# A change to a kernel

A Trainium2 kernel in raw Bass. Each change is traced through the code before it is run; then its result is given, and at the end why.

## The inputs

The reference program's inputs, by name, type and shape:

~~~text
x: float32 [4, 256, 256]
ctx_2048: float32 [4, 256, 256]
L0_ffn_gate_w: float32 [64, 256]
L0_ffn_e_bias: float32 [64]
L0_ffn_gate_proj: float32 [64, 176, 256]
L0_ffn_up_proj: float32 [64, 176, 256]
L0_ffn_down_proj: float32 [64, 256, 176]
L0_ffn_shared_gate_w: float32 [352, 256]
L0_ffn_shared_up_w: float32 [352, 256]
L0_ffn_shared_down_w: float32 [256, 352]
~~~

## The kernel

This version passes the check below. Parts that the changes do not touch are left out, as marked.

~~~python
import concourse.bass as bass
from concourse import mybir
from contextlib import ExitStack
def xattn_moe_kernel(
    nc: bass.Bass,
    x: bass.AP,
    ctx_kn: bass.AP,
    gate_kn: bass.AP,
    e_bias: bass.AP,
    w_gu: bass.AP,
    w_down: bass.AP,
    ws_gu: bass.AP,
# ... lines 13 to 16 left out
):
    fp32, bf16, fp16, i32 = mybir.dt.float32, mybir.dt.bfloat16, mybir.dt.float16, mybir.dt.int32
    ALU = mybir.AluOpType
    ACT = mybir.ActivationFunctionType
    X = mybir.AxisListType.X
    P = 128
    T, H = x.shape
    BATCH = ctx_kn.shape[0]
    E = gate_kn.shape[1]
    I = w_down.shape[1]
# ... lines 27 to 32 stand in the diff
    ROW = H + E
    LN_EPS, FP8_MAX, ACT_EPS, W_EPS, SCALE = 1e-5, 448.0, 1e-4, 1e-6, 2.5
    I0, I1 = 96, I - 96
    MAX_SLOTS = (T * TOPK + E * (P - 1)) // P
    R = 4
# ... lines 38 to 43 left out
    with ctx:
        def sb(name, shape, dt=fp32):
            return ctx.enter_context(nc.sbuf_tensor(name, shape, dt))
        def sem(name):
            return ctx.enter_context(nc.semaphore(name))
        ident = sb("ident", [P, P])
        ident_bf = sb("ident_bf", [P, P], bf16)
# ... lines 51 to 54 left out
        tie = sb("tie", [P, NGROUP, NGROUP])
# ... lines 56 to 59 left out
        x_sb = sb("x_sb", [P, C, H])
        c_sb = sb("c_sb", [P, BATCH * KB, H])
        gate_sb = sb("gate_sb", [P, KB, E])
        bias_sb = sb("bias_sb", [P, E])
# ... lines 64 to 66 left out
        stats = sb("stats", [P, C, 6])
        mv = sb("mv", [P, C, 2])
        var_e = sb("var_e", [P, C])
        std = sb("std", [P, C])
        rstd = sb("rstd", [P, C])
        nt = sb("nt", [P, C])
        early = sb("early", [P, 3 * C * H])
        ln = early[:, 0:C * H].rearrange("p (c h) -> p c h", c=C)
        qv = early[:, C * H:2 * C * H]
        qm = early[:, 2 * C * H:3 * C * H]
        xq = sb("xq", [P, C, H], bf16)
        cq = sb("cq", [P, BATCH * KB, H], bf16)
        amax = sb("amax", [P, C * KB])
        qs = sb("qs", [P, C * KB])
        dq = sb("dq", [P, C * KB])
        camax = sb("camax", [P, C * KB])
        cmx = sb("cmx", [16, 1])
        cdiag = sb("cdiag", [16, 16])
# ... lines 85 to 90 stand in the diff
        xfT = sb("xfT", [P, C, KB, P])
        scores = sb("scores", [P, C, E])
        choice = sb("choice", [P, C, E])
        gtop = sb("gtop", [P, C * NGROUP, 8])
        gsc = sb("gsc", [P, C, NGROUP])
        gcmp = sb("gcmp", [P, C, NGROUP, NGROUP])
        geq = sb("geq", [P, C, NGROUP, NGROUP])
        grank = sb("grank", [P, C * NGROUP])
        gmask = sb("gmask", [P, C * NGROUP])
        masked = sb("masked", [P, C, E])
        top8 = sb("top8", [P, C, 8])
        replaced = sb("replaced", [P, C, E])
        mask = sb("mask", [P, C, E])
        mask_bf = sb("mask_bf", [P, C, E], bf16)
# ... lines 105 to 107 left out
        cnt = sb("cnt", [E, 1])
        ntl = sb("ntl", [E, 1])
        ntl_bf = sb("ntl_bf", [E, P], bf16)
        base = sb("base", [P, E])
        cum_col = sb("cum_col", [E, 1])
        pos = sb("pos", [P, C, E])
        pos8 = sb("pos8", [P, C, 8])
        posj = sb("posj", [P, C, 8])
        posp = sb("posp", [P, C, 8])
# ... lines 117 to 123 stand in the diff
        padv = sb("padv", [P, COLS])
        idx_tab = sb("idx_tab", [P, COLS], i32)
        slot_tab = sb("slot_tab", [1, COLS + 1], i32)
        quads_f = sb("quads_f", [1, 2])
        s_silu = sb("s_silu", [P, 2, I])
        s_up = sb("s_up", [P, 2, I])
        s_int = sb("s_int", [P, 2, I])
        s_iT = sb("s_iT", [I0, 2, 2, P])
        s_out = sb("s_out", [P, 2, H])
        fin = sb("fin", [P, C, H])
        gu_ring = sb("gu_ring", [P, R, KB * GU])
        d0_ring = sb("d0_ring", [I0, R, H])
        d1_ring = sb("d1_ring", [I1, R, H])
        rows = sb("rows", [P, R, ROW])
        wcol = sb("wcol", [P, R])
        gidx = sb("gidx", [P, R], i32)
        sidx = sb("sidx", [P, R], i32)
        rT = sb("rT", [P, 2, KB, P])
        silu = sb("silu", [P, 2, I])
        inter = sb("inter", [P, 2, I])
        iT = sb("iT", [I0, 2, 2, P])
        y = sb("y", [P, R, H])
# ... lines 146 to 164 stand in the diff
        acc_in = [sem(f"acc_in{a}") for a in range(2)]
        pool_go = sem("pool_go")
        wcol_ok = sem("wcol_ok")
        gidx_ok, sidx_ok = sem("gidx_ok"), sem("sidx_ok")
        rT_ps, rT_ok, gu_ps, silu_ok, inter_ok, iT_ps, iT_ok, out_ps, y_ok = (
            sem(n) for n in ("rT_ps", "rT_ok", "gu_ps", "silu_ok", "inter_ok", "iT_ps", "iT_ok", "out_ps", "y_ok"))
        acc_ld = [sem(f"acc_ld{c}") for c in range(C)]
        y_sum, done = sem("y_sum"), sem("done")
        block = ctx.enter_context(nc.Block())
        def chunks(dram, cols=None):
            return dram[0:T, 0:(cols or dram.shape[1])].rearrange("(c p) h -> p c h", p=P)
        MADE = 17
        def expert_of(eng, slot):
            return eng.value_load(slot_tab[0:1, bass.ds(slot, 1)], min_val=0, max_val=E - 1)
        def load_gu(eng, e, r):
            eng.dma_start(gu_ring[:, r, :], w_gu[bass.ds(e, 1), :, :].rearrange("a p n -> (a p) n")).then_inc(gu_in[r], 16)
        def load_down(eng, e, r):
            eng.dma_start(d0_ring[:, r, :], w_down[bass.ds(e, 1), 0:I0, :].rearrange("a i h -> (a i) h")).then_inc(d_in[r], 16)
            eng.dma_start(d1_ring[:, r, :], w_down[bass.ds(e, 1), I0:I, :].rearrange("a i h -> (a i) h")).then_inc(d_in[r], 16)
# ... lines 184 to 190 stand in the diff
            pool.indirect_dma_start(
                out=rows[:, r, :], out_offset=None, in_=xfw,
                in_offset=bass.IndirectOffsetOnAxis(ap=gidx[:, r:r + 1], axis=0),
                bounds_check=T + P - 1, oob_is_err=True).then_inc(row_in[r], 16)
        def add_chunk(pool, c):
            pool.wait_ge(sh_outc, c + 1)
            pool.tensor_tensor(fin[:, c, :], s_out[:, c % 2, :], x1[:, c, :], ALU.add).then_inc(sh_fin, 1)
# ... lines 198 to 203 stand in the diff
                act.wait_ge(sh_fin, c - 1)
            act.activation(s_out[:, c % 2, :], OB[c % 2][:, 0:H], ACT.Copy).then_inc(sh_outc, 1)
        def copy_rows(v, e, r, b):
            v.tensor_copy(wcol[:, r:r + 1], rows[:, r, bass.ds(e + H, 1)]).then_inc(wcol_ok, 1)
            v.tensor_copy(rT[:, b, :, :], XT[b][:, 0:H].rearrange("p (k t) -> p k t", k=KB)).then_inc(rT_ok, 1)
        def combine(v, r, count):
            v.wait_ge(silu_ok, count)
            v.wait_ge(wcol_ok, count)
            v.scalar_tensor_tensor(inter[:, r % 2, :], silu[:, r % 2, :], wcol[:, r:r + 1],
                                   GB[r % 2][:, I:GU], ALU.mult, ALU.mult).then_inc(inter_ok, 1)
        def turn(pe, src, b, to):
            pe.transpose(to[0:I0, 0:P], src[:, b, 0:I0], ident[:, :])
# ... lines 216 to 222 stand in the diff
            sp.dma_start(sd0_sb[:, :, :], ws_down[:, 0:I0, :].rearrange("a i h -> i a h")).then_inc(ld_sh, 16)
            sp.dma_start(sd1_sb[:, :, :], ws_down[:, I0:I, :].rearrange("a i h -> i a h")).then_inc(ld_sh, 16)
            sp.wait_ge(made, MADE)
            sp.dma_start(xfw[T:T + P, :], zeros[:, :]).then_inc(rows_st, 16)
            sp.wait_ge(xf_ok, C)
            sp.dma_start(chunks(xfw, H), xf[:, :, :]).then_inc(rows_st, 16)
            sp.wait_ge(cw_ok, 1)
            sp.dma_start(xfw[0:T, H:ROW].rearrange("(c p) h -> p c h", p=P), cw[:, :, :]).then_inc(rows_st, 16)
            sp.wait_ge(tabs_ok, 1)
# ... lines 232 to 236 left out
            with sp.Fori(0, QUADS) as i:
                with sp.If(i < quads):
                    for r in range(R):
                        e = expert_of(sp, i * R + (r + R))
                        sp.wait_ge(gu_ps, i * R + (r + 1))
                        load_gu(sp, e, r)
                        sp.wait_ge(out_ps, i * R + (r + 1))
                        load_down(sp, e, r)
            for r in range(R):
                sp.wait_ge(gu_in[r], quads * 16 + 16)
                sp.wait_ge(d_in[r], quads * 32 + 32)
            for a in range(2):
                sp.wait_ge(acc_in[a], quads * (16 * R // 2) + 32)
            for c in range(C):
                sp.dma_start(y0[:, c, :], acc[0][c * P:(c + 1) * P, :]).then_inc(acc_ld[c], 16)
                sp.dma_start(y1[:, c, :], acc[1][c * P:(c + 1) * P, :]).then_inc(acc_ld[c], 16)
            for c in range(C):
                sp.wait_ge(y_sum, c + 1)
                sp.dma_start(out[c * P:(c + 1) * P, :], y0[:, c, :]).then_inc(done, 16)
            sp.wait_ge(done, 16 * C)
        @block.gpsimd
        def _(pool):
            steps = [0]
            def step(ins):
                steps[0] += 1
                ins.then_inc(made, 1)
            def cut(t, pattern, mult, op, fill):
                pool.affine_select(out=t, in_=t, compare_op=op, fill=fill, base=0, pattern=pattern,
                                   channel_multiplier=mult).then_inc(made, 1)
# ... lines 266 to 279 left out
            cut(tie[:, :, :], [[1, NGROUP], [-1, NGROUP]], 0, ALU.is_gt, 0.0)
            step(pool.iota(iota_row[:, :], pattern=[[1, COLS]], base=0, channel_multiplier=0,
                           allow_small_or_imprecise_dtypes=True))
            step(pool.iota(iota_k[:, :, :], pattern=[[1, COLS], [0, TOPK]], base=0, channel_multiplier=0,
                           allow_small_or_imprecise_dtypes=True))
            step(pool.iota(part_pad[:, :], pattern=[[0, 1]], base=T + 1, channel_multiplier=1,
                           allow_small_or_imprecise_dtypes=True))
            step(pool.iota(token1[:, :], pattern=[[P, C]], base=1, channel_multiplier=1,
                           allow_small_or_imprecise_dtypes=True))
            assert steps[0] == MADE
# ... lines 290 to 306 stand in the diff
                pool.wait_ge(gidx_ok, R + f + 1)
                gather(pool, f)
            quads = quads_of(pool)
            with pool.Fori(0, QUADS) as i:
                with pool.If(i < quads):
                    for r in range(R):
                        pool.wait_ge(rT_ok, i * R + (r + 3))
                        pool.wait_ge(gidx_ok, i * R + (r + AHEAD + 1))
                        gather(pool, (r + 2) % R)
# ... lines 316 to 319 left out
                        pool.indirect_dma_start(
                            out=acc[r % 2], out_offset=bass.IndirectOffsetOnAxis(ap=sidx[:, r:r + 1], axis=0),
                            in_=y[:, r, :], in_offset=None, bounds_check=T + P - 1, oob_is_err=True,
                            compute_op=ALU.add).then_inc(acc_in[r % 2], 16)
            for r in range(R):
                pool.wait_ge(row_in[r], quads * 16 + (32 if r < 2 else 16))
        @block.scalar
        def _(act):
# ... lines 328 to 362 stand in the diff
            quads = quads_of(act)
            with act.Fori(0, QUADS) as i:
                with act.If(i < quads):
                    for r in range(R):
# ... lines 367 to 369 left out
                        act.activation(silu[:, (r + 1) % 2, :], GB[(r + 1) % 2][:, 0:I], ACT.Silu).then_inc(silu_ok, 1)
        @block.vector
        def _(v):
            made_by = [0]
            def step(ins):
                made_by[0] += 1
# ... lines 376 to 505 stand in the diff
            step(v.tensor_scalar(ntl[:, :], cnt[:, :], ROUND, ROUND, ALU.add, ALU.subtract))
            settle()
            v.tensor_copy(ntl_bf[:, :], ntl[:, 0:1].to_broadcast([E, P])).then_inc(ntl_ok, 1)
            v.wait_ge(cum_ps, 1)
            step(v.tensor_scalar(base[:, :], bank[1][:, E:2 * E], float(P), 1.0, ALU.mult, ALU.add))
            step(v.tensor_copy(cum_col[:, :], bank[1][0:E, 2 * E:2 * E + 1]))
            step(v.tensor_scalar(quads_f[:, 0:1], bank[1][0:1, E - 1:E], 1.0 / R, (R - 1.0) / R - 0.375, ALU.mult, ALU.add))
            settle()
            step(v.tensor_tensor(pos[:, :, :], bank[0][:, :].rearrange("p (c e) -> p c e", c=C),
                                 base[:, :].unsqueeze(1).to_broadcast([P, C, E]), ALU.add))
            v.tensor_scalar(slot_ge[:, :], iota_row[0:E, :], cum_col[:, 0:1], None, ALU.is_ge).then_inc(ge_ok, 1)
# ... lines 517 to 531 left out
            for c in range(C):
                v.tensor_tensor(oh_s[:, c, :, :], posj_h[:, c, :].unsqueeze(1).to_broadcast([P, COLS, TOPK]),
                                iota_k[:, :, :], ALU.is_equal).then_inc(ohs_ok, 1)
                v.tensor_tensor(oh_p[:, c, :, :], posp_h[:, c, :].unsqueeze(1).to_broadcast([P, P, TOPK]),
                                iota_k[:, 0:P, :], ALU.is_equal).then_inc(ohp_ok, 1)
# ... lines 537 to 546 left out
            v.tensor_tensor(cw[:, :, :], cw[:, :, :], winv[:, :].unsqueeze(2).to_broadcast([P, C, E]), ALU.mult).then_inc(cw_ok, 1)
            v.wait_ge(slot_ps, 1)
            step(v.tensor_scalar(slot_tab[:, 0:COLS], bank[1][0:1, 256:256 + COLS], E - 1.0, None, ALU.min))
            step(v.tensor_scalar(slot_tab[:, COLS:COLS + 1], quads_f[:, 0:1], ROUND, ROUND, ALU.add, ALU.subtract))
            v.wait_ge(tab_ps, 1)
            step(v.tensor_scalar(padv[:, :], bank[0][:, 0:COLS], 0.0, part_pad[:, 0:1], ALU.is_equal, ALU.mult))
            settle()
            v.scalar_tensor_tensor(idx_tab[:, :], bank[0][:, 0:COLS], -1.0, padv[:, :], ALU.add, ALU.add).then_inc(tabs_ok, 1)
            v.wait_ge(tabs_ok, 1)
# ... lines 556 to 561 stand in the diff
                v.tensor_copy(gidx[:, f:f + 1], idx_tab[:, R + f:R + f + 1]).then_inc(gidx_ok, 1)
            combine(v, 0, 1)
            with v.Fori(0, QUADS) as i:
                with v.If(i < quads):
                    for r in range(R):
# ... lines 567 to 571 left out
                        v.tensor_copy(gidx[:, g:g + 1], idx_tab[:, bass.ds(i * R + (r + AHEAD), 1)]).then_inc(gidx_ok, 1)
# ... lines 573 to 575 left out
                        v.tensor_copy(y[:, r, :], OB[r % 2][:, 0:H]).then_inc(y_ok, 1)
            for c in range(C):
                v.wait_ge(acc_ld[c], 32)
                v.tensor_tensor(y0[:, c, :], y0[:, c, :], y1[:, c, :], ALU.add).then_inc(y_sum, 1)
        @block.tensor
        def _(pe):
            pe.wait_ge(made, MADE)
            pe.wait_ge(camax_ok, 1)
# ... lines 584 to 622 stand in the diff
                ins.then_inc(sh_gu, 1)
            def shared_down(u):
                c, h = u // 2, u % 2
                pe.wait_ge(sh_iTc, u + 1)
                if h == 0 and c >= 2:
                    pe.wait_ge(sh_outc, c - 1)
                pe.matmul(OB[c % 2][:, 0:H], s_iT[0:I0, u % 2, 0, :], sd0_sb[:, h, :], start=(h == 0), stop=False)
                ins = pe.matmul(OB[c % 2][:, 0:H], s_iT[0:I1, u % 2, 1, :], sd1_sb[:, h, :], start=False, stop=(h == 1))
                if h == 1:
                    ins.then_inc(sh_out, 1)
            def shared_unit(u):
                if u + 1 < 2 * C:
                    shared_gu(u + 1)
                if u >= 1:
                    shared_down(u - 1)
# ... lines 638 to 644 stand in the diff
                                  start=(d == 0), stop=(d == c))
                for c in range(C):
                    ins = pe.matmul(bank[1][0:E, 0:1], mask_bf[:, c, :], ones_bf[:, 0:1], start=(c == 0), stop=(c == C - 1))
                ins.then_inc(cnt_ps, 1)
            def cumulate():
                pe.wait_ge(ntl_ok, 1)
                pe.matmul(bank[1][:, 0:2 * E], ntl_bf[:, :], trie_bf[:, :, :].rearrange("p a e -> p (a e)"), start=True, stop=True)
                pe.matmul(bank[1][0:E, 2 * E:2 * E + 1], trie_bf[:, 0, :], ntl_bf[:, 0:1], start=True, stop=True).then_inc(cum_ps, 1)
            def slot_experts():
                pe.wait_ge(ge_ok, 1)
                pe.matmul(bank[1][0:1, 256:256 + COLS], ones_f[0:E, 0:1], slot_ge[:, :], start=True, stop=True).then_inc(slot_ps, 1)
            def places():
                for n in range(C * 8):
                    c = n // 8
                    if n % 8 == 0:
                        pe.wait_ge(ohj_ok, c + 1)
                        pe.wait_ge(ohp_ok, c + 1)
# ... lines 662 to 668 stand in the diff
                shared_unit(u)
                if u in between:
                    between[u]()
            shared_down(2 * C - 1)
            def turn_rows(r, b):
                for k in range(KB):
                    ins = pe.transpose(XT[b][:, k * P:(k + 1) * P], rows[:, r, k * P:(k + 1) * P], ident[:, :])
                ins.then_inc(rT_ps, 1)
            def gate_up(r, b):
                for k in range(KB):
                    ins = pe.matmul(GB[b][:, 0:GU], rT[:, b, k, :], gu_ring[:, r, k * GU:(k + 1) * GU],
                                    start=(k == 0), stop=(k == KB - 1))
                ins.then_inc(gu_ps, 1)
# ... lines 682 to 689 left out
            with pe.Fori(0, QUADS) as i:
                with pe.If(i < quads):
                    for r in range(R):
# ... lines 693 to 703 left out
                        pe.matmul(OB[b][:, 0:H], iT[0:I1, b, 1, :], d1_ring[:, r, :], start=False, stop=True).then_inc(out_ps, 1)
def kernel(x, ctx_2048, L0_ffn_gate_w, L0_ffn_e_bias, L0_ffn_gate_proj, L0_ffn_up_proj, L0_ffn_down_proj,
# ... lines 706 to 735 left out
    ins = [nc.dram_tensor(k, v.shape, mybir.dt.from_np(v.dtype), kind="ExternalInput").ap() for k, v in host.items()]
# ... lines 737 to 742 left out
~~~

## The check

Each version is built for the chip and then run in the instruction-level simulator with its race detector on. The run must end, and the outputs must be finite and agree with the reference within bounds. A version can fail by a data race, a semaphore race, a deadlock, NaN or inf, wrong values, a read of memory that it has not written, or a refusal by the build. The simulator fills memory that was never written with NaN and refuses most reads of bytes that still belong to an earlier tile.

## Change 1, to the kernel above

~~~diff
--- before.py
+++ after.py
@@ -27,6 +27,7 @@
     GU = 2 * I
     C = T // P
     CPB = C // BATCH
+    HC = C // 2
     KB = H // P
     TOPK, NGROUP, TOPG = 8, 8, 4
     GSZ = E // NGROUP
@@ -85,6 +86,10 @@
         cqs = sb("cqs", [P, C * KB])
         cdq = sb("cdq", [P, C * KB])
         dqq = sb("dqq", [P, C, KB, KB])
+        early_c = sb("early_c", [P, 2 * C * H])
+        cv = early_c[:, 0:C * H]
+        cm = early_c[:, C * H:2 * C * H]
+        att = sb("att", [P, 2, H])
         xqT = sb("xqT", [P, C, KB, P], bf16)
         x1 = sb("x1", [P, C, H])
         xf = sb("xf", [P, C, H])
@@ -117,7 +122,7 @@
         posj_h = sb("posj_h", [P, C, 8], fp16)
         posp_h = sb("posp_h", [P, C, 8], fp16)
         iota_k = sb("iota_k", [P, COLS, TOPK], fp16)
-        oh_p = sb("oh_p", [P, C, P, TOPK], fp16)
+        oh_p = early_c[:, 0:C * P * TOPK // 2].bitcast(fp16).rearrange("p (c q k) -> p c q k", c=C, k=TOPK)
         oh_s = early[:, 0:C * 8 * COLS // 2].bitcast(fp16).rearrange("p (c j k) -> p c j k", c=C, k=TOPK)
         oh_j = sb("oh_j", [P, C, COLS, TOPK], fp16)
         slot_ge = sb("slot_ge", [E, COLS])
@@ -146,19 +151,22 @@
         y0, y1 = x_sb, c_sb
         bank = [ctx.enter_context(nc.psum_tensor(f"bank{b}", [P, 512], fp32)) for b in range(8)]
         XT, GB, IT, OB = bank[0:2], bank[2:4], bank[4:6], bank[6:8]
-        ld_x, ld_c, ld_gate, ld_bias, ld_sh = (sem(n) for n in ("ld_x", "ld_c", "ld_gate", "ld_bias", "ld_sh"))
+        ld_x = [sem(f"ld_x{h}") for h in range(2)]
+        ld_c, ld_gate, ld_bias, ld_sh = (sem(n) for n in ("ld_c", "ld_gate", "ld_bias", "ld_sh"))
+        cqs_ok, dqq_ok = sem("cqs_ok"), sem("dqq_ok")
         made = sem("made")
         dve = sem("dve")
         ln_var, ln_std = sem("ln_var"), sem("ln_std")
-        camax_ok, camaxT_ok, cmx_ok, cbc_ok = (sem(n) for n in ("camax_ok", "camaxT_ok", "cmx_ok", "cbc_ok"))
+        camax_ok, camaxT_ok, cmx_v, cmx_ok, cbc_ok = (sem(n) for n in ("camax_ok", "camaxT_ok", "cmx_v", "cmx_ok", "cbc_ok"))
+        cv_ok, cm_ok, cq_ok, t_ok, tx_ok = (sem(n) for n in ("cv_ok", "cm_ok", "cq_ok", "t_ok", "tx_ok"))
         xq_ok, xqT_ps, xqT_ok, att_ps, att_used = (sem(n) for n in ("xq_ok", "xqT_ps", "xqT_ok", "att_ps", "att_used"))
         xf_ok, xfT_ps, xfT_ok, logit_ps, score_ok = (sem(n) for n in ("xf_ok", "xfT_ps", "xfT_ok", "logit_ps", "score_ok"))
         mask_ok, cnt_ps, ntl_ok, cum_ps = (sem(n) for n in ("mask_ok", "cnt_ps", "ntl_ok", "cum_ps"))
         ohs_ok, ohj_ok, ohp_ok = (sem(n) for n in ("ohs_ok", "ohj_ok", "ohp_ok"))
         tab_ps, ge_ok, slot_ps, tabs_ok = (sem(n) for n in ("tab_ps", "ge_ok", "slot_ps", "tabs_ok"))
         rows_st, cw_ok, zero_ok = sem("rows_st"), sem("cw_ok"), sem("zero_ok")
-        sh_gu, sh_act, sh_int, sh_iT, sh_iTc, sh_out, sh_outc, sh_fin = (
-            sem(n) for n in ("sh_gu", "sh_act", "sh_int", "sh_iT", "sh_iTc", "sh_out", "sh_outc", "sh_fin"))
+        sh_gu, sh_act, sh_up, sh_int, sh_iT, sh_iTc, sh_out, sh_outc, sh_fin = (
+            sem(n) for n in ("sh_gu", "sh_act", "sh_up", "sh_int", "sh_iT", "sh_iTc", "sh_out", "sh_outc", "sh_fin"))
         row_in = [sem(f"row_in{r}") for r in range(R)]
         gu_in = [sem(f"gu_in{r}") for r in range(R)]
         d_in = [sem(f"d_in{r}") for r in range(R)]
@@ -184,7 +192,7 @@
         def quads_of(eng):
             return eng.value_load(slot_tab[0:1, COLS:COLS + 1], min_val=1, max_val=QUADS)
         ONE_HOTS_AT = {8: [0, 1, 2], 9: [3, 4, 5], 10: [6, 7]}
-        FIRST_ROWS_AT = 12
+        VECTOR_FROM = 12
         def gather(pool, r):
             pool.wait_ge(rows_st, 48)
             pool.sem_inc(pool_go, 1)
@@ -198,6 +206,9 @@
         def copy_iT(eng, to, b):
             eng.activation(to[0:I0, b, 0, :], IT[b][0:I0, 0:P], ACT.Copy)
             return eng.activation(to[0:I1, b, 1, :], IT[b][0:I1, P:2 * P], ACT.Copy)
+        def vector_out(v, c):
+            v.wait_ge(sh_out, c + 1)
+            v.tensor_tensor(fin[:, c, :], OB[c % 2][:, 0:H], x1[:, c, :], ALU.add).then_inc(sh_fin, 1)
         def shared_out(act, c):
             act.wait_ge(sh_out, c + 1)
             if c >= 2:
@@ -216,7 +227,9 @@
             return pe.transpose(to[0:I1, P:2 * P], src[:, b, I0:I], ident[:, :])
         @block.sync
         def _(sp):
-            sp.dma_start(x_sb[:, :, :], chunks(x)).then_inc(ld_x, 16)
+            for h in range(2):
+                sp.dma_start(x_sb[:, h * HC:(h + 1) * HC, :],
+                             x[h * HC * P:(h + 1) * HC * P, :].rearrange("(c p) n -> p c n", p=P)).then_inc(ld_x[h], 16)
             sp.dma_start(gate_sb[:, :, :], gate_kn.rearrange("(k p) e -> p k e", p=P)).then_inc(ld_gate, 16)
             sp.dma_start(bias_sb[:, :], e_bias.partition_broadcast(P)).then_inc(ld_bias, 16)
             sp.dma_start(sgu_sb[:, :, :], ws_gu.rearrange("a p n -> p a n")).then_inc(ld_sh, 16)
@@ -290,17 +303,25 @@
             for a in range(2):
                 pool.dma_start(acc[a][T:T + P, :], zeros[:, 0:H]).then_inc(acc_in[a], 16)
             pool.dma_start(chunks(acc[1]), zeros[:, 0:H].unsqueeze(1).to_broadcast([P, C, H])).then_inc(acc_in[1], 16)
-            for u in range(2 * C):
-                pool.wait_ge(sh_act, 2 * (u + 1))
+            pool.wait_ge(cv_ok, C * KB)
+            pool.wait_ge(cm_ok, 1)
+            pool.tensor_tensor(cv[:, :], cv[:, :], cm[:, :], ALU.add).then_inc(cq_ok, 1)
+            pool.wait_ge(cq_ok, 1)
+            pool.tensor_tensor(cq[:, :, :].rearrange("p a n -> p (a n)"), cv[:, :], cm[:, :], ALU.subtract).then_inc(cq_ok, 1)
+            for c in range(C):
+                pool.wait_ge(t_ok, KB * (c + 1))
+                pool.tensor_tensor(att[:, c % 2, :], att[:, c % 2, :], x_sb[:, c, :], ALU.add).then_inc(tx_ok, 1)
+            for u in range(VECTOR_FROM):
+                pool.wait_ge(sh_act, u + 1)
+                pool.wait_ge(sh_up, u + 1)
                 pool.tensor_tensor(s_int[:, u % 2, :], s_silu[:, u % 2, :], s_up[:, u % 2, :], ALU.mult).then_inc(sh_int, 1)
                 if u % 2 == 0 and u >= 4:
                     add_chunk(pool, u // 2 - 2)
-                if u == FIRST_ROWS_AT:
-                    for r in range(R):
-                        pool.wait_ge(gidx_ok, r + 1)
-                        gather(pool, r)
-            add_chunk(pool, C - 2)
-            add_chunk(pool, C - 1)
+            add_chunk(pool, VECTOR_FROM // 2 - 2)
+            for r in range(R):
+                pool.wait_ge(gidx_ok, r + 1)
+                gather(pool, r)
+            add_chunk(pool, VECTOR_FROM // 2 - 1)
             pool.wait_ge(sh_fin, C)
             pool.dma_start(chunks(acc[0]), fin[:, :, :]).then_inc(acc_in[0], 16)
             for f in range(2):
@@ -328,35 +349,54 @@
             act.dma_start(c_sb[:, :, :], ctx_kn.rearrange("b (k p) n -> p (b k) n", p=P)).then_inc(ld_c, 16)
             act.wait_ge(ln_var, 1)
             act.activation(std[:, :], var_e[:, :], ACT.Sqrt).then_inc(ln_std, 1)
-            for b in range(2):
-                act.wait_ge(xqT_ps, b + 1)
-                act.activation(xqT[:, 4 * b:4 * b + 4, :, :], bank[2 + b][:, :].bitcast(bf16).rearrange(
-                    "p (c k t) -> p c k t", c=4, k=KB), ACT.Copy).then_inc(xqT_ok, 1)
-            act.wait_ge(ln_var, 2)
-            act.activation(std[:, :], var_e[:, :], ACT.Sqrt).then_inc(ln_std, 1)
-            for b in range(C // 2):
-                act.wait_ge(xfT_ps, b + 1)
-                act.activation(xfT[:, 2 * b:2 * b + 2, :, :], bank[b][:, :].rearrange(
-                    "p (c k t) -> p c k t", c=2, k=KB), ACT.Copy).then_inc(xfT_ok, 1)
-            act.wait_ge(logit_ps, 1)
-            act.activation(scores[:, :, :], bank[4][:, :].rearrange("p (c e) -> p c e", c=C), ACT.Sigmoid).then_inc(score_ok, 1)
+            act.wait_ge(cqs_ok, 1)
+            act.wait_ge(ld_c, 16)
+            for s in range(C * KB):
+                a, n = s // KB, s % KB
+                act.activation(cv[:, s * P:(s + 1) * P], c_sb[:, a, n * P:(n + 1) * P], ACT.Copy,
+                               scale=cqs[:, s:s + 1]).then_inc(cv_ok, 1)
+            def second_root(h):
+                act.wait_ge(ln_var, 2 + h)
+                act.activation(std[:, h * HC:(h + 1) * HC], var_e[:, h * HC:(h + 1) * HC], ACT.Sqrt).then_inc(ln_std, 1)
+            act.wait_ge(dqq_ok, CPB)
+            for h in range(2):
+                act.wait_ge(xqT_ps, h + 1)
+                act.activation(xqT[:, h * HC:(h + 1) * HC, :, :], bank[2 + h][:, :].bitcast(bf16).rearrange(
+                    "p (c k t) -> p c k t", c=HC, k=KB), ACT.Copy).then_inc(xqT_ok, 1)
+                for c in range(h * HC, (h + 1) * HC):
+                    act.wait_ge(att_ps, 2 * c + 1)
+                    if c >= 2:
+                        act.wait_ge(att_used, c - 1)
+                    for n in range(KB):
+                        act.activation(att[:, c % 2, n * P:(n + 1) * P], bank[4 + c % 2][:, n * P:(n + 1) * P], ACT.Copy,
+                                       scale=dqq[:, c, 0, n:n + 1]).then_inc(t_ok, 1)
+                    if c == HC + 1:
+                        second_root(0)
+            second_root(1)
+            for h in range(2):
+                for b in range(h * HC // 2, (h + 1) * HC // 2):
+                    act.wait_ge(xfT_ps, b + 1)
+                    act.activation(xfT[:, 2 * b:2 * b + 2, :, :], bank[b][:, :].rearrange(
+                        "p (c k t) -> p c k t", c=2, k=KB), ACT.Copy).then_inc(xfT_ok, 1)
+                act.wait_ge(logit_ps, h + 1)
+                act.activation(scores[:, h * HC:(h + 1) * HC, :], bank[4 + h][:, 0:HC * E].rearrange(
+                    "p (c e) -> p c e", c=HC), ACT.Sigmoid).then_inc(score_ok, 1)
             for u in range(2 * C):
                 act.wait_ge(sh_gu, u + 1)
                 if u >= 2:
                     act.wait_ge(sh_int, u - 1)
                 act.activation(s_silu[:, u % 2, :], GB[u % 2][:, 0:I], ACT.Silu).then_inc(sh_act, 1)
-                act.activation(s_up[:, u % 2, :], GB[u % 2][:, I:GU], ACT.Copy).then_inc(sh_act, 1)
+                if u < VECTOR_FROM:
+                    act.activation(s_up[:, u % 2, :], GB[u % 2][:, I:GU], ACT.Copy).then_inc(sh_up, 1)
                 act.wait_ge(sh_iT, u + 1)
                 copy_iT(act, s_iT, u % 2).then_inc(sh_iTc, 1)
-                if u % 2 == 0 and u >= 4:
+                if u % 2 == 0 and 4 <= u < VECTOR_FROM + 2:
                     shared_out(act, u // 2 - 2)
                 if u in ONE_HOTS_AT:
                     for c in ONE_HOTS_AT[u]:
                         act.wait_ge(ohs_ok, c + 1)
                         act.activation(oh_j[:, c, :, :], oh_s[:, c, :, :], ACT.Copy,
                                        scale=token1[:, c:c + 1]).then_inc(ohj_ok, 1)
-            shared_out(act, C - 2)
-            shared_out(act, C - 1)
             act.wait_ge(gu_ps, 1)
             act.activation(silu[:, 0, :], GB[0][:, 0:I], ACT.Silu).then_inc(silu_ok, 1)
             act.wait_ge(tabs_ok, 1)
@@ -376,130 +416,156 @@
                 ins.then_inc(dve, 1)
             def settle():
                 v.wait_ge(dve, made_by[0])
-            def norm_stats(src, n):
-                for c in range(C):
+            def norm_stats(src, c0, c1):
+                for c in range(c0, c1):
                     step(v.bn_stats(stats[:, c, :], src[:, c, :]))
                 settle()
-                for c in range(C):
+                for c in range(c0, c1):
                     step(v.bn_aggr(mv[:, c, :], stats[:, c, :]))
                 settle()
-                v.tensor_scalar(var_e[:, :], mv[:, :, 1], LN_EPS, None, ALU.add).then_inc(ln_var, 1)
+                v.tensor_scalar(var_e[:, c0:c1], mv[:, c0:c1, 1], LN_EPS, None, ALU.add).then_inc(ln_var, 1)
+            def norm_rstd(c0, c1, n):
+                cs = slice(c0, c1)
                 v.wait_ge(ln_var, n)
                 v.wait_ge(ln_std, n)
-                step(v.reciprocal(rstd[:, :], std[:, :]))
-                settle()
-                step(v.tensor_tensor(nt[:, :], rstd[:, :], rstd[:, :], ALU.mult))
-                settle()
-                step(v.tensor_tensor(nt[:, :], nt[:, :], var_e[:, :], ALU.mult))
-                settle()
-                step(v.tensor_scalar(nt[:, :], nt[:, :], -0.5, 1.5, ALU.mult, ALU.add))
-                settle()
-                step(v.tensor_tensor(rstd[:, :], rstd[:, :], nt[:, :], ALU.mult))
+                step(v.reciprocal(rstd[:, cs], std[:, cs]))
+                settle()
+                step(v.tensor_tensor(nt[:, cs], rstd[:, cs], rstd[:, cs], ALU.mult))
+                settle()
+                step(v.scalar_tensor_tensor(nt[:, cs], nt[:, cs], -0.5, var_e[:, cs], ALU.mult, ALU.mult))
+                settle()
+                step(v.scalar_tensor_tensor(rstd[:, cs], nt[:, cs], 1.5, rstd[:, cs], ALU.add, ALU.mult))
                 settle()
             def normalise(dst, src, c):
                 return v.tensor_scalar(dst[:, c, :], src[:, c, :], mv[:, c, 0:1], rstd[:, c:c + 1],
                                        ALU.subtract, ALU.mult)
-            def quantise(dst, src, scale):
-                seg = "p (s n) -> p s n"
-                step(v.tensor_tensor(qv[:, :].rearrange(seg, n=P), src, scale.unsqueeze(2).to_broadcast([P, C * KB, P]), ALU.mult))
-                settle()
-                step(v.tensor_scalar(qm[:, :].bitcast(i32), qv[:, :].bitcast(i32), 0x7F800000, None, ALU.bitwise_and))
-                settle()
-                step(v.tensor_scalar(qm[:, :], qm[:, :], 2.0 ** -6, 1.5 * 2.0 ** 20, ALU.max, ALU.mult))
-                settle()
-                step(v.tensor_tensor(qv[:, :], qv[:, :], qm[:, :], ALU.add))
-                settle()
-                return v.tensor_tensor(dst, qv[:, :].rearrange(seg, n=P), qm[:, :].rearrange(seg, n=P), ALU.subtract)
-            def scales(src, floor, mul, div):
+            def magnitude(to, of):
+                step(v.tensor_scalar(to.bitcast(i32), of.bitcast(i32), 0x7F800000, None, ALU.bitwise_and))
+                settle()
+                return v.tensor_scalar(to, to, 2.0 ** -6, 1.5 * 2.0 ** 20, ALU.max, ALU.mult)
+            def scales(src, floor, mul, div, to):
                 step(v.tensor_scalar(div[:, :], src, floor, None, ALU.max))
                 settle()
                 step(v.reciprocal(mul[:, :], div[:, :]))
                 settle()
-                step(v.tensor_scalar(mul[:, :], mul[:, :], FP8_MAX, None, ALU.mult))
-                step(v.tensor_scalar(div[:, :], div[:, :], 1.0 / FP8_MAX, None, ALU.mult))
-                settle()
+                v.tensor_scalar(mul[:, :], mul[:, :], FP8_MAX, None, ALU.mult).then_inc(to, 1)
+                v.tensor_scalar(div[:, :], div[:, :], 1.0 / FP8_MAX, None, ALU.mult).then_inc(to, 1)
+            for h in range(2):
+                v.wait_ge(ld_x[h], 16)
+                for c in range(h * HC, (h + 1) * HC):
+                    step(v.bn_stats(stats[:, c, :], x_sb[:, c, :]))
+            settle()
+            for c in range(C):
+                step(v.bn_aggr(mv[:, c, :], stats[:, c, :]))
+            settle()
+            v.tensor_scalar(var_e[:, :], mv[:, :, 1], LN_EPS, None, ALU.add).then_inc(ln_var, 1)
             v.wait_ge(ld_c, 16)
             v.tensor_reduce(camax[:, :], c_sb[:, :, :].rearrange("p a (n m) -> p (a n) m", m=P), X, ALU.max,
                             apply_absolute_value=True).then_inc(camax_ok, 1)
+            norm_rstd(0, C, 1)
+            for c in range(HC):
+                step(normalise(ln, x_sb, c))
             v.wait_ge(camaxT_ok, 1)
-            step(v.tensor_reduce(cmx[:, :], bank[0][0:16, 0:P], X, ALU.max))
-            settle()
+            v.tensor_reduce(cmx[:, :], bank[0][0:16, 0:P], X, ALU.max).then_inc(cmx_v, 1)
+            v.wait_ge(cmx_v, 1)
             v.tensor_scalar(cdiag[:, :], ident[0:16, 0:16], cmx[:, 0:1], None, ALU.mult).then_inc(cmx_ok, 1)
+            for c in range(HC, C):
+                step(normalise(ln, x_sb, c))
             v.wait_ge(cbc_ok, 1)
-            scales(bank[1][:, 0:C * KB], W_EPS, cqs, cdq)
-            step(quantise(cq[:, :, :].rearrange("p a (n m) -> p (a n) m", m=P),
-                          c_sb[:, :, :].rearrange("p a (n m) -> p (a n) m", m=P), cqs[:, :]))
-            v.wait_ge(ld_x, 16)
-            norm_stats(x_sb, 1)
-            for c in range(C):
-                step(normalise(ln, x_sb, c))
-            settle()
-            step(v.tensor_reduce(amax[:, :], ln[:, :, :].rearrange("p c (k m) -> p (c k) m", m=P), X, ALU.max,
-                                 apply_absolute_value=True))
-            settle()
-            scales(amax[:, :], ACT_EPS, qs, dq)
-            quantise(xq[:, :, :].rearrange("p c (k m) -> p (c k) m", m=P),
-                     ln[:, :, :].rearrange("p c (k m) -> p (c k) m", m=P), qs[:, :]).then_inc(xq_ok, 1)
+            scales(bank[1][:, 0:C * KB], W_EPS, cqs, cdq, cqs_ok)
+            ln_seg = ln.rearrange("p c (k m) -> p (c k) m", m=P)
+            step(v.tensor_reduce(amax[:, :], ln_seg, X, ALU.max, apply_absolute_value=True))
+            settle()
+            scales(amax[:, :], ACT_EPS, qs, dq, dve)
+            made_by[0] += 2
+            settle()
+            for h in range(2):
+                ss, es = slice(h * C, (h + 1) * C), slice(h * HC * H, (h + 1) * HC * H)
+                step(v.tensor_tensor(qv[:, es].rearrange("p (s n) -> p s n", n=P), ln_seg[:, ss, :],
+                                     qs[:, ss].unsqueeze(2).to_broadcast([P, C, P]), ALU.mult))
+                settle()
+                step(magnitude(qm[:, es], qv[:, es]))
+                settle()
+                step(v.tensor_tensor(qv[:, es], qv[:, es], qm[:, es], ALU.add))
+                settle()
+                v.tensor_tensor(xq[:, h * HC:(h + 1) * HC, :].rearrange("p c n -> p (c n)"), qv[:, es], qm[:, es],
+                                ALU.subtract).then_inc(xq_ok, 1)
+                if h == 0:
+                    v.wait_ge(cv_ok, C * KB)
+                    magnitude(cm[:, :], cv[:, :]).then_inc(cm_ok, 1)
+            v.wait_ge(cqs_ok, 2)
             for h in range(CPB):
-                step(v.tensor_tensor(
+                v.tensor_tensor(
                     dqq[:, h::CPB, :, :], dq[:, :].rearrange("p (c k) -> p c k", k=KB)[:, h::CPB, :].unsqueeze(3)
-                    .to_broadcast([P, BATCH, KB, KB]), cdq[:, :].rearrange("p (b k n) -> p b k n", b=BATCH, k=KB), ALU.mult))
-            settle()
-            for c in range(C):
-                v.wait_ge(att_ps, c + 1)
-                ps = bank[4 + c % 4][:, :].rearrange("p (k n) -> p k n", k=KB)
-                for k in range(KB):
-                    for n in range(KB):
-                        cols = slice(n * P, (n + 1) * P)
-                        ins = v.scalar_tensor_tensor(x1[:, c, cols], ps[:, k, cols], dqq[:, c, k, n:n + 1],
-                                                     (x_sb if k == 0 else x1)[:, c, cols], ALU.mult, ALU.add)
-                        if (k, n) == (KB - 1, KB - 1):
-                            ins.then_inc(att_used, 1)
-                        else:
-                            step(ins)
-                    if k == 0:
-                        settle()
+                    .to_broadcast([P, BATCH, KB, KB]), cdq[:, :].rearrange("p (b k n) -> p b k n", b=BATCH, k=KB),
+                    ALU.mult).then_inc(dqq_ok, 1)
+            v.wait_ge(dqq_ok, CPB)
+            def attend(c):
+                v.wait_ge(att_ps, 2 * c + 2)
+                v.wait_ge(tx_ok, c + 1)
+                for n in range(KB):
+                    cols = slice(n * P, (n + 1) * P)
+                    ins = v.scalar_tensor_tensor(x1[:, c, cols], bank[6 + c % 2][:, cols], dqq[:, c, 1, n:n + 1],
+                                                 att[:, c % 2, cols], ALU.mult, ALU.add)
+                    if n == KB - 1:
+                        ins.then_inc(att_used, 1)
+                    else:
+                        step(ins)
+            for c in range(HC):
+                attend(c)
+            v.wait_ge(att_used, HC)
+            settle()
+            norm_stats(x1, 0, HC)
+            attend(HC)
+            norm_rstd(0, HC, 2)
+            for c in range(HC):
+                normalise(xf, x1, c).then_inc(xf_ok, 1)
+            for c in range(HC + 1, C):
+                attend(c)
             v.wait_ge(att_used, C)
             settle()
-            norm_stats(x1, 2)
-            for c in range(C):
+            norm_stats(x1, HC, C)
+            norm_rstd(HC, C, 3)
+            for c in range(HC, C):
                 normalise(xf, x1, c).then_inc(xf_ok, 1)
-            v.wait_ge(score_ok, 1)
             v.wait_ge(ld_bias, 16)
-            step(v.tensor_tensor(choice[:, :, :], scores[:, :, :], bias_sb[:, :].unsqueeze(1).to_broadcast([P, C, E]), ALU.add))
-            settle()
-            for c in range(C):
-                for g in range(NGROUP):
-                    step(v.max(gtop[:, c * NGROUP + g, :], choice[:, c, g * GSZ:(g + 1) * GSZ]))
-            settle()
-            step(v.tensor_tensor(gsc[:, :, :].rearrange("p c g -> p (c g)"), gtop[:, :, 0], gtop[:, :, 1], ALU.add))
-            settle()
-            shape = [P, C, NGROUP, NGROUP]
-            other, own = gsc[:, :, :].unsqueeze(2).to_broadcast(shape), gsc[:, :, :].unsqueeze(3).to_broadcast(shape)
-            step(v.tensor_tensor(gcmp[:, :, :, :], other, own, ALU.is_gt))
-            step(v.tensor_tensor(geq[:, :, :, :], other, own, ALU.is_equal))
-            settle()
-            step(v.tensor_tensor(geq[:, :, :, :], geq[:, :, :, :], tie[:, :, :].unsqueeze(1).to_broadcast(shape), ALU.mult))
-            settle()
-            step(v.tensor_tensor(gcmp[:, :, :, :], gcmp[:, :, :, :], geq[:, :, :, :], ALU.add))
-            settle()
-            step(v.tensor_reduce(grank[:, :], gcmp[:, :, :, :].rearrange("p c g o -> p (c g) o"), X, ALU.add))
-            settle()
-            step(v.tensor_scalar(gmask[:, :], grank[:, :], float(TOPG), None, ALU.is_lt))
-            settle()
-            step(v.tensor_tensor(masked[:, :, :].rearrange("p c (g s) -> p (c g) s", s=GSZ),
-                                 choice[:, :, :].rearrange("p c (g s) -> p (c g) s", s=GSZ),
-                                 gmask[:, :].unsqueeze(2).to_broadcast([P, C * NGROUP, GSZ]), ALU.mult))
-            settle()
-            for c in range(C):
-                step(v.max(top8[:, c, :], masked[:, c, :]))
-            settle()
-            for c in range(C):
-                step(v.match_replace(replaced[:, c, :], top8[:, c, :], masked[:, c, :], -3.0e38))
-            settle()
-            v.tensor_tensor(mask_bf[:, :, :], replaced[:, :, :], masked[:, :, :], ALU.not_equal).then_inc(mask_ok, 1)
-            step(v.tensor_tensor(mask[:, :, :], replaced[:, :, :], masked[:, :, :], ALU.not_equal))
-            settle()
+            for h in range(2):
+                cs, gs = slice(h * HC, (h + 1) * HC), slice(h * HC * NGROUP, (h + 1) * HC * NGROUP)
+                v.wait_ge(score_ok, h + 1)
+                step(v.tensor_tensor(choice[:, cs, :], scores[:, cs, :], bias_sb[:, :].unsqueeze(1).to_broadcast([P, HC, E]), ALU.add))
+                settle()
+                for c in range(h * HC, (h + 1) * HC):
+                    for g in range(NGROUP):
+                        step(v.max(gtop[:, c * NGROUP + g, :], choice[:, c, g * GSZ:(g + 1) * GSZ]))
+                settle()
+                step(v.tensor_tensor(gsc[:, cs, :].rearrange("p c g -> p (c g)"), gtop[:, gs, 0], gtop[:, gs, 1], ALU.add))
+                settle()
+                shape = [P, HC, NGROUP, NGROUP]
+                other, own = gsc[:, cs, :].unsqueeze(2).to_broadcast(shape), gsc[:, cs, :].unsqueeze(3).to_broadcast(shape)
+                step(v.tensor_tensor(gcmp[:, cs, :, :], other, own, ALU.is_gt))
+                step(v.tensor_tensor(geq[:, cs, :, :], other, own, ALU.is_equal))
+                settle()
+                step(v.tensor_tensor(geq[:, cs, :, :], geq[:, cs, :, :], tie[:, :, :].unsqueeze(1).to_broadcast(shape), ALU.mult))
+                settle()
+                step(v.tensor_tensor(gcmp[:, cs, :, :], gcmp[:, cs, :, :], geq[:, cs, :, :], ALU.add))
+                settle()
+                step(v.tensor_reduce(grank[:, gs], gcmp[:, cs, :, :].rearrange("p c g o -> p (c g) o"), X, ALU.add))
+                settle()
+                step(v.tensor_scalar(gmask[:, gs], grank[:, gs], float(TOPG), None, ALU.is_lt))
+                settle()
+                step(v.tensor_tensor(masked[:, cs, :].rearrange("p c (g s) -> p (c g) s", s=GSZ),
+                                     choice[:, cs, :].rearrange("p c (g s) -> p (c g) s", s=GSZ),
+                                     gmask[:, gs].unsqueeze(2).to_broadcast([P, HC * NGROUP, GSZ]), ALU.mult))
+                settle()
+                for c in range(h * HC, (h + 1) * HC):
+                    step(v.max(top8[:, c, :], masked[:, c, :]))
+                settle()
+                for c in range(h * HC, (h + 1) * HC):
+                    step(v.match_replace(replaced[:, c, :], top8[:, c, :], masked[:, c, :], -3.0e38))
+                settle()
+                v.tensor_tensor(mask_bf[:, cs, :], replaced[:, cs, :], masked[:, cs, :], ALU.not_equal).then_inc(mask_ok, 1)
+                step(v.tensor_tensor(mask[:, cs, :], replaced[:, cs, :], masked[:, cs, :], ALU.not_equal))
+                settle()
             v.wait_ge(cnt_ps, 1)
             step(v.tensor_scalar(cnt[:, :], bank[1][0:E, 0:1], 1.0 / P, (P - 1.0) / P - HALF, ALU.mult, ALU.add))
             settle()
@@ -556,6 +622,12 @@
             for r in range(R):
                 v.tensor_copy(gidx[:, r:r + 1], idx_tab[:, r:r + 1]).then_inc(gidx_ok, 1)
             quads = quads_of(v)
+            for u in range(VECTOR_FROM, 2 * C):
+                v.wait_ge(sh_act, u + 1)
+                v.tensor_tensor(s_int[:, u % 2, :], s_silu[:, u % 2, :], GB[u % 2][:, I:GU], ALU.mult).then_inc(sh_int, 1)
+                if u % 2 == 0 and u > VECTOR_FROM:
+                    vector_out(v, u // 2 - 1)
+            vector_out(v, C - 1)
             for f in range(2):
                 v.wait_ge(rT_ps, f + 1)
                 copy_rows(v, expert_of(v, f), f, f)
@@ -584,39 +656,49 @@
             pe.transpose(bank[0][0:16, 0:P], camax[:, :], ident[:, :]).then_inc(camaxT_ok, 1)
             pe.wait_ge(cmx_ok, 1)
             pe.matmul(bank[1][:, 0:16], ones_f[0:16, :], cdiag[:, :], start=True, stop=True).then_inc(cbc_ok, 1)
-            pe.wait_ge(xq_ok, 1)
+            pe.wait_ge(cq_ok, 2)
+            for h in range(2):
+                pe.wait_ge(xq_ok, h + 1)
+                to = bank[2 + h][:, :].bitcast(bf16).rearrange("p (c k t) -> p c k t", c=HC, k=KB)
+                for c in range(HC):
+                    for k in range(KB):
+                        ins = pe.transpose(to[:, c, k, :], xq[:, h * HC + c, k * P:(k + 1) * P], ident_bf[:, :])
+                ins.then_inc(xqT_ps, 1)
             for c in range(C):
-                to = bank[2 + c // 4][:, :].bitcast(bf16).rearrange("p (c k t) -> p c k t", c=4, k=KB)
+                pe.wait_ge(xqT_ok, c // HC + 1)
+                if c >= 2:
+                    pe.wait_ge(att_used, c - 1)
                 for k in range(KB):
-                    ins = pe.transpose(to[:, c % 4, k, :], xq[:, c, k * P:(k + 1) * P], ident_bf[:, :])
-                if c % 4 == 3:
-                    ins.then_inc(xqT_ps, 1)
-            for c in range(C):
-                pe.wait_ge(xqT_ok, c // 4 + 1)
-                if c >= 4:
-                    pe.wait_ge(att_used, c - 3)
-                for k in range(KB):
-                    ins = pe.matmul(bank[4 + c % 4][:, k * H:(k + 1) * H], xqT[:, c, k, :],
-                                    cq[:, (c // CPB) * KB + k, :], start=True, stop=True)
-                ins.then_inc(att_ps, 1)
-            for c in range(C):
-                pe.wait_ge(xf_ok, c + 1)
-                for k in range(KB):
-                    at = ((c % 2) * KB + k) * P
-                    ins = pe.transpose(bank[c // 2][:, at:at + P], xf[:, c, k * P:(k + 1) * P], ident[:, :])
-                if c % 2:
-                    ins.then_inc(xfT_ps, 1)
-            pe.wait_ge(ld_gate, 16)
-            for c in range(C):
-                pe.wait_ge(xfT_ok, c // 2 + 1)
-                for k in range(KB):
-                    ins = pe.matmul(bank[4][:, c * E:(c + 1) * E], xfT[:, c, k, :], gate_sb[:, k, :],
-                                    start=(k == 0), stop=(k == KB - 1))
-            ins.then_inc(logit_ps, 1)
+                    pe.matmul(bank[4 + 2 * k + c % 2][:, 0:H], xqT[:, c, k, :],
+                              cq[:, (c // CPB) * KB + k, :], start=True, stop=True).then_inc(att_ps, 1)
+            def turn_normalised(h):
+                for c in range(h * HC, (h + 1) * HC):
+                    pe.wait_ge(xf_ok, c + 1)
+                    for k in range(KB):
+                        at = ((c % 2) * KB + k) * P
+                        ins = pe.transpose(bank[c // 2][:, at:at + P], xf[:, c, k * P:(k + 1) * P], ident[:, :])
+                    if c % 2:
+                        ins.then_inc(xfT_ps, 1)
+            def logits(h):
+                pe.wait_ge(ld_gate, 16)
+                for c in range(h * HC, (h + 1) * HC):
+                    pe.wait_ge(xfT_ok, c // 2 + 1)
+                    at = (c - h * HC) * E
+                    for k in range(KB):
+                        ins = pe.matmul(bank[4 + h][:, at:at + E], xfT[:, c, k, :], gate_sb[:, k, :],
+                                        start=(k == 0), stop=(k == KB - 1))
+                ins.then_inc(logit_ps, 1)
+            for h in range(2):
+                turn_normalised(h)
+                logits(h)
             def shared_gu(u):
                 c, h = u // 2, u % 2
                 if u >= 2:
-                    pe.wait_ge(sh_act, 2 * (u - 1))
+                    if u - 2 < VECTOR_FROM:
+                        pe.wait_ge(sh_up, u - 1)
+                        pe.wait_ge(sh_act, u - 1)
+                    else:
+                        pe.wait_ge(sh_int, u - 1)
                 for k in range(KB):
                     ins = pe.matmul(GB[u % 2][:, 0:GU], xfT[:, c, k, :], sgu_sb[:, h, k * GU:(k + 1) * GU],
                                     start=(k == 0), stop=(k == KB - 1))
@@ -638,7 +720,7 @@
                 pe.wait_ge(sh_int, u + 1)
                 turn(pe, s_int, u % 2, IT[u % 2]).then_inc(sh_iT, 1)
             def counts():
-                pe.wait_ge(mask_ok, 1)
+                pe.wait_ge(mask_ok, 2)
                 for c in range(C):
                     for d in range(c + 1):
                         pe.matmul(bank[0][:, c * E:(c + 1) * E], (tri_bf if d == c else ones_bf)[:, :], mask_bf[:, d, :],
@@ -662,7 +744,6 @@
                     ins = pe.matmul(bank[0][:, 0:COLS], oh_p[:, c, :, n % 8], oh_j[:, c, :, n % 8], start=(n == 0), stop=(n == C * 8 - 1))
                 ins.then_inc(tab_ps, 1)
             pe.wait_ge(ld_sh, 48)
-            pe.wait_ge(score_ok, 1)
             shared_gu(0)
             between = {4: counts, 5: cumulate, 6: slot_experts, 11: places}
             for u in range(2 * C):
~~~

### Trace

1. Hunks in order.
- `HC = C // 2`.
- `early_c`, split into `cv` and `cm`, plus `att`, a ring of two. `oh_p` becomes a view of `early_c`.
- `ld_x` becomes two semaphores. New: `cqs_ok`, `dqq_ok`, `cmx_v`, `cv_ok`, `cm_ok`, `cq_ok`, `t_ok`, `tx_ok`, `sh_up`.
- `FIRST_ROWS_AT` goes and `VECTOR_FROM = 12` comes.
- `vector_out` added: reads OB, writes `fin`.
- x is loaded in two halves.
- gpsimd: context quantise tail, `att + x`, and the product for only 12 units. `add_chunk` is regrouped.
- scalar: context scaling into `cv`, `att` scaling, split roots and scores. `shared_out` gets a bound and its two tail calls are removed.
- vector: halves of the norm, quantise and routing; the last four shared units.
- tensor: attention in banks 4 to 7, logits in banks 4 and 5, new waits in `shared_gu`, `score_ok` wait removed.

2. Constants. `c=4, k=KB` in one bf16 view of a bank (1024 elements) gives KB = 2 and H = 256. `ONE_HOTS_AT` lists chunks 0 to 7, so C = 8, HC = 4, and there are 16 shared units. `early_c` holds 2*8*256 = 4096 fp32. The `oh_p` view takes 8*128*8/2 = 4096, an exact fit. Net growth is about 2 KiB for `att`, which is small.

3. Does `oh_p` overwrite `cv` or `cm` while gpsimd reads them? gpsimd's last read carries `cq_ok` = 2, and tensor has `pe.wait_ge(cq_ok, 2)` before the transposes. The attention, `att_ps` and then the vector engine's one-hots follow from that. This closes.

4. Context quantise. Scalar writes 16 pieces of `cv` after `cqs_ok` 1 and `ld_c` 16. Vector waits `cv_ok` 16, builds `cm`, increments `cm_ok`. gpsimd adds, waits `cq_ok` 1, then subtracts into `cq`. All of gpsimd's operands are in SBUF, which the Trainium skill requires because GpSimd has no PSUM access. The read-after-write across gpsimd instructions has its own wait.

5. `scales(..., dve)` followed by `made_by[0] += 2`: two increments go to `dve` and two are counted, so the next `settle()` covers both.

6. Attention ring. Chunk 0: tensor writes banks 4 and 6. Scalar waits `att_ps` 1 and fills `att[0]`, raising `t_ok` to 2. gpsimd adds x, `tx_ok` 1. Vector waits `att_ps` 2 and `tx_ok` 1. Chunk 5: tensor waits `att_used` 4, so chunk 3's readers of banks 5 and 7 are done. Scalar's own wait, `c - 1` = 4, frees `att[1]`. Chunk 7 waits for 6 in the same way.

7. Can the split root deadlock? Scalar, after chunk 5, waits `ln_var` 2. Vector gives it after `attend(3)`, before `attend(4)`. Vector's `norm_rstd(0, HC, 2)` needs `ln_std` 2, so scalar must finish chunk 5, which needs only `att_used` 4. Vector had reached 4 before the stats, so nothing is circular. `second_root(1)` needs `ln_var` 3, after all eight chunks, which scalar has already served.

8. Banks after attention. `logits(0)` writes bank 4 after `xfT_ok`, which scalar gives after its last `att` copy. `turn_normalised(1)` writes banks 2 and 3, whose `xqT` copies were waited for through `xqT_ok` 2. With `score_ok` gone, `shared_gu(0)` writes bank 2, whose reader is `xfT` copy b = 2, covered by `xfT_ok` 4 in `logits(1)`. `turn(0)` writes bank 4 after `sh_int` 1, hence after `sh_act` 1, which scalar issues after both Sigmoids; its queue is strict FIFO by the Trainium skill's TensorE page. No conflict found.

9. Is `sh_int`, now raised by two engines, ambiguous? Units 0 to 11 come from gpsimd, 12 to 15 from vector. Vector's unit 12 needs `sh_act` 13. Scalar reaches unit 12's Silu only after `sh_iT` 12, from turn(11), which waited for `sh_int` 12. So gpsimd's twelve precede vector's first. `shared_gu(14)` waits `sh_int` 13, after vector has read GB[0]. These hold.

10. Who finishes each output chunk? Scalar's calls are `if u % 2 == 0 and 4 <= u < VECTOR_FROM + 2: shared_out(act, u // 2 - 2)`. The bound is 14, so u takes 4, 6, 8, 10, 12, giving chunks 0, 1, 2, 3, 4. The two tail calls are removed. `sh_outc` is incremented once per `shared_out`, so it ends at 5.
Vector's calls: in the loop over 12 to 15, `u > VECTOR_FROM` and even leaves u = 14, `vector_out(v, 6)`; then `vector_out(v, C - 1)`, chunk 7. These raise `sh_fin`, not `sh_outc`.
Chunk 5 has no `shared_out` and no `vector_out`.

11. Who waits for chunk 5? gpsimd runs `add_chunk` for 0 to 3 in its loop (u = 4, 6, 8, 10), then `VECTOR_FROM // 2 - 2` = 4, the gathers, then `VECTOR_FROM // 2 - 1` = 5. `add_chunk(5)` has `pool.wait_ge(sh_outc, c + 1)`, that is 6. The count stops at 5.
Tensor: `shared_down` with h = 0 and c >= 2 has `pe.wait_ge(sh_outc, c - 1)`. Chunk 6 (u = 12) needs 5, which arrives. Chunk 7 (u = 14) needs 6, which never arrives. `shared_down(14)` is called from `shared_unit(15)`, before turn(15).

12. Could an unprinted scalar line raise `sh_outc` once more? Scalar's block from its first load to the `silu_ok` line is in the diff, and it is the only caller of `shared_out`. The omitted lines 367 to 369 are inside the expert loop, behind `act.wait_ge(gu_ps, 1)`. Tensor's `gate_up` comes after the shared units, so it cannot run while tensor is blocked. Scalar itself needs `sh_iT` 16 for unit 15, which comes from turn(15), behind the blocked wait. The chain is stuck.

13. Does an earlier step stop it first? `places` at unit 11 needs `ohj_ok` 8, given by scalar at unit 10. Vector then forms the tables and `gidx`, and does unit 12. gpsimd's gathers have their `gidx_ok`. Units 12 to 14 proceed. Routing halves use disjoint slices, and `counts` now waits `mask_ok` 2, so both mask halves are written. No race appears before the stall.

14. Weighing: the count of five increments against waits for six on `sh_outc` holds on every schedule, and it stops both gpsimd at `add_chunk(5)` and tensor at `shared_down(14)`. The other new accesses traced above were closed by printed lines. The forecast is a hang.

Verdict before the run: it deadlocks (chance of passing: 4 in 100).

### Result

The version deadlocked.

~~~text
DeadlockException: Deadlock detected!
simulate(): machine quiescent with 30 timeline(s) still parked — deadlock:
  core 0 I-1278: parked on SemWait { wait: SyncWait { sync_type: semaphore, id: 152, ant_name: Some("sh_out"), wait_mode: sem_ge_imm, wait_value: Some(8), wait_reg: None }, receive_overhead_ns: 7 }
  core 0 I-1910: parked on SemWait { wait: SyncWait { sync_type: semaphore, id: 153, ant_name: Some("sh_outc"), wait_mode: sem_ge_imm, wait_value: Some(6), wait_reg: None }, receive_overhead_ns: 29 }
  core 0 I-2062: parked on SemWait { wait: SyncWait { sync_type: semaphore, id: 175, ant_name: Some("gu_ps"), wait_mode: sem_ge_reg, wait_value: None, wait_reg: Some("SP_tmp_195") }, receive_overhead_ns: 0 }
  core 0 I-488: parked on SemWait { wait: SyncWait { sync_type: semaphore, id: 153, ant_name: Some("sh_outc"), wait_mode: sem_ge_imm, wait_value: Some(6), wait_reg: None }, receive_overhead_ns: 35 }
[cut]
~~~

## Trying a fix

Steps 10 and 11 found it: I-488 and I-1910 both wait for `sh_outc` 6, the counts of `add_chunk(5)` and `shared_down(14)`; `sh_out` 8 is `vector_out(7)` behind them. The bound `VECTOR_FROM + 2` must admit u = 14, so scalar copies chunk 5. The message is cut.

~~~diff
--- before.py
+++ after.py
@@ -391,5 +391,5 @@
                 act.wait_ge(sh_iT, u + 1)
                 copy_iT(act, s_iT, u % 2).then_inc(sh_iTc, 1)
-                if u % 2 == 0 and 4 <= u < VECTOR_FROM + 2:
+                if u % 2 == 0 and 4 <= u < VECTOR_FROM + 4:
                     shared_out(act, u // 2 - 2)
                 if u in ONE_HOTS_AT:
~~~

With u = 14 admitted, `sh_outc` reaches 6. That call needs `sh_out` 6, from `shared_down(11)`, and `sh_fin` 4, from `add_chunk(3)`, both earlier. Vector's first `sh_fin` follows `sh_int` 12, which gpsimd raises after `add_chunk(3)`, so it cannot stand in for that count. Eight `sh_fin` increments then come from six plus two calls. The remaining risk is a left-out wait for `sh_outc` 8, or a race in the expert phase that the stall hid. Chance of passing: 86 in 100.

The patched version passed the check.

The run confirms that the sixth `sh_outc` increment ends the stall and that no second fault stops the check; the patched version was not run on a chip. The patch cures the fault and gives up no part of the change. Giving chunk 5 to `vector_out` would be another place, but `add_chunk(5)` and `shared_down`'s wait would have to change with it.

## Why change 1 failed

A wait for at least a count never passes when the program's increments add up to less. Before the change scalar's loop had no upper bound, so its lag of two chunks did no harm: u = 14 served chunk 5, and two tail calls served chunks 6 and 7. A chip would hang as well, by the same count; not run.

The trace in hindsight. Steps 10 and 11 decided it, and both hold. Step 12 touched left-out lines, but closed them by the printed expert loop behind `act.wait_ge(gu_ps, 1)`. The first result settles step 13's question whether something stops the run earlier: the stall at chunk 5 came first.

That result left open turn(15)'s wait on step 9's `sh_int`, raised by two engines, and the shared `sh_fin`, which the trace did not examine. The patched version keeps both and passed, so the check found no race in either. For `sh_fin` the forecast gives the order: vector's first increment follows gpsimd's fourth, so it comes after the increments that scalar's wait for chunk 5 counts.

To carry over. When a change splits the last iterations of a pipelined loop between two engines and removes tail calls, list which engine handles each chunk and compare every semaphore's total increments with its largest waited value; a loop that works two chunks behind needs its bound moved by that lag, counted in the loop's own units, or tail calls for the chunks that the bound leaves out.
